# A change to a kernel

A Trainium2 kernel in raw Bass. Each change is traced through the code before it is run; then its result is given, and at the end why.

## The inputs

From the reference program:

~~~python
kernel_name = 'mk_decoder_postln_d4_seqx_r8_a9c818'
~~~

The reference program's inputs, by name, type and shape:

~~~text
x: float32 [16, 64, 128]
ctx_1024: float32 [16, 64, 128]
mask_BxSx1_ff1: float32 [16, 64, 1]
mask_BxS2_bk0: bool [16, 64]
mask_SxS2_bk1: bool [64, 64]
mask_Bx1xSxS2_ik1: int32 [16, 1, 64, 64]
L0_attn_Wq_w: float32 [128, 128]
L0_attn_Wq_b: float32 [128]
L0_attn_Wk_w: float32 [128, 128]
L0_attn_Wk_b: float32 [128]
L0_attn_Wv_w: float32 [128, 128]
L0_attn_Wv_b: float32 [128]
L0_attn_Wo_w: float32 [128, 128]
L0_attn_Wo_b: float32 [128]
L0_attn_Ww_w: float32 [16, 128]
L0_attn_Ww_b: float32 [16]
L0_attn_Wr_w: float32 [16, 128]
L0_attn_Wr_b: float32 [16]
L0_xattn_WQ: float32 [128, 128]
L0_xattn_bQ: float32 [128]
L0_xattn_WK: float32 [128, 128]
L0_xattn_bK: float32 [128]
L0_xattn_WV: float32 [128, 128]
L0_xattn_bV: float32 [128]
L0_xattn_WO: float32 [128, 128]
L0_xattn_bO: float32 [128]
L0_ffn_wqkv: float32 [2, 128, 1536]
L0_ffn_q_scale: float32 [2, 64]
L0_ffn_k_scale: float32 [2, 64]
L0_ffn_wo: float32 [2, 512, 128]
L0_ffn_ln_g: float32 [2, 128]
L0_ffn_ln_b: float32 [2, 128]
L0_ffn_w1: float32 [2, 128, 682]
L0_ffn_b1: float32 [2, 682]
L0_ffn_w2: float32 [2, 341, 128]
L0_ffn_b2: float32 [2, 128]
L1_attn_W_qkv: float32 [384, 128]
L1_xattn_Wq: float32 [128, 128]
L1_xattn_bq: float32 [128]
L1_xattn_Wk: float32 [128, 128]
L1_xattn_bk: float32 [128]
L1_xattn_Wv: float32 [128, 128]
L1_xattn_bv: float32 [128]
L1_xattn_Wo: float32 [128, 128]
L1_xattn_bo: float32 [128]
L1_ffn_scores: float32 [512, 8]
L1_ffn_expert_weights: float32 [512, 2]
L1_ffn_top_experts: int32 [512, 2]
L1_ffn_w1: float32 [128, 1024]
L1_ffn_w2: float32 [1024, 128]
L2_attn_W_in: float32 [128, 128]
L2_attn_b_in: float32 [128]
L2_attn_W_out: float32 [128, 128]
L2_attn_b_out: float32 [128]
L2_attn_decay: float32 []
L2_attn_mix: float32 []
L2_xattn_Wqkv: float32 [128, 384]
L2_xattn_bqkv: float32 [384]
L2_xattn_Wo: float32 [128, 128]
L2_xattn_bo: float32 [128]
L2_ffn_w_router: float32 [16, 128]
L2_ffn_gate_up_proj: float32 [16, 128, 512]
L2_ffn_down_proj: float32 [16, 256, 128]
L2_ffn_w_gate: float32 [256, 128]
L2_ffn_w_up: float32 [256, 128]
L2_ffn_w_down: float32 [128, 256]
L3_attn_W_q: float32 [128, 128]
L3_attn_W_k: float32 [128, 128]
L3_attn_W_v: float32 [128, 128]
L3_attn_W_o: float32 [128, 128]
L3_attn_b_o: float32 [128]
L3_attn_rel_emb: float32 [511, 8]
L3_xattn_Wq: float32 [128, 128]
L3_xattn_Wk: float32 [128, 128]
L3_xattn_Wv: float32 [128, 128]
L3_xattn_Wo: float32 [128, 128]
L3_ffn_Wg: float32 [8, 128]
L3_ffn_W1: float32 [8, 128, 512]
L3_ffn_b1: float32 [8, 512]
L3_ffn_W2: float32 [8, 512, 128]
L3_ffn_b2: float32 [8, 128]
~~~

## The kernel

This version passes the check below. Parts that the changes do not touch are left out, as marked.

~~~python
from contextlib import ExitStack
import numpy as np
import concourse.bass as bass
from concourse import mybir
ALU = mybir.AluOpType
ACT = mybir.ActivationFunctionType
F32 = mybir.dt.float32
I32 = mybir.dt.int32
U8 = mybir.dt.uint8
BF16 = mybir.dt.bfloat16
AX = mybir.AxisListType
P = 128
B, S = 16, 64
TOK = B * S
HALF = TOK // 2
NB = HALF // S
NT = HALF // P
HID = int(P * 4 * 2 / 3)
CH = [(0, 128), (128, 128), (256, HID - 256)]
EPS = 1e-5
BIG = 3e38
NE2, NF2 = 16, 256
NE3, NF3 = 8, 512
ATT = ["x0", "a1", "x1", "x2", "a3", "x3"]
FIRST = [("Aw", 416), ("Ab", 416), ("ident", 128), ("blocks", 128), ("seq_of", 8), ("neghalf", 1)]
REST = [("Ao", 128), ("Abo", 128), ("fold", 64), ("par16", 2), ("par32", 2), ("pair16", 8), ("quad16", 4), ("quad32", 8),
        ("causal", 64), ("not_first", 512), ("down16", 16), ("down8", 8), ("cosq", 64), ("sinq", 64),
        ("cosk", 64), ("sink", 64)]
for _a in ATT:
    REST += [(f"{_a}.q", 128), (f"{_a}.k", 128), (f"{_a}.v", 128), (f"{_a}.o", 128),
             (f"{_a}.bq", 1), (f"{_a}.bk", 1), (f"{_a}.bv", 128), (f"{_a}.bo", 128)]
for _l in range(2):
    REST += [(f"f{_l}.b1a", 3), (f"f{_l}.b1g", 3), (f"f{_l}.b2", 1), (f"f{_l}.g", 1), (f"f{_l}.b", 1),
             (f"f{_l}.qs", 64), (f"f{_l}.ks", 64), (f"f{_l}.qsr", 64), (f"f{_l}.ksr", 64)]
REST += [("ema.in", 128), ("ema.out", 128), ("ema.bin", 1), ("ema.bout", 128),
         ("decay", 1), ("mix", 1), ("e2.r", 16), ("e2.g", 256), ("e2.u", 256), ("e2.d", 256),
         ("e3.r", 8), ("e3.b1", 32), ("e3.b2", 128), ("rel", 64)]
EARLY = []
for _l in range(2):
    EARLY += [(f"f{_l}.wqkv", 1536), (f"f{_l}.wo", 512), (f"f{_l}.w1", 2 * HID), (f"f{_l}.w2", 384)]
EARLY += [("g.w1", 1024), ("g.w2", 1024)]
def columns(names):
    at, n = {}, 0
    for name, w in names:
        at[name] = (n, w)
        n += w
    return at, n
class Tally:
    def __init__(self):
        self.count = {}
    def __call__(self, sem, n=1):
        self.count[id(sem)] = self.count.get(id(sem), 0) + n
        return self.count[id(sem)]
    def now(self, sem):
        return self.count.get(id(sem), 0)
ATT_STEPS = {"project": 0, "kv": -0.01, "scores": 1.91, "turn": 2.92, "values": 3.93, "fold": 5.24,
             "residual": 6.22, "finish": 7.26}
REL_STEPS = {"project": 0, "kv": -0.01, "rel": 1.01, "scores": 4.64, "turn": 5.65, "values": 6.66, "fold": 7.97,
             "residual": 8.95, "finish": 9.99}
TAIL_STEPS = {"back": 0, "residual": 1.0, "finish": 2.72}
EMA_STEPS = {"mix": 0, "inner": 1.01, "back": 2.02, "residual": 3.03, "finish": 4.04}
CONTEXT_EARLY = (3.0, 1.0)
GAP = 1.37
SHIFT = {("dve", "finish"): -0.5, ("dve", "project"): 0.24, ("act", "turn"): -0.03, ("pool", "project"): -0.3,
# ... lines 65 to 82 left out
def lagged(steps, n):
    for i in range(n + len(steps)):
        for lag, step in enumerate(steps):
            if 0 <= i - lag < n:
                yield step, i - lag
LOCAL_STEPS = {"rotate": -0.01, "turn_qk": 0.7, "scores": 2.01, "soft": 3.02, "turn": 4.03, "values": 5.04,
               "out": 6.05, "shift": 6.79, "stats": 8.07, "norm": 9.38, "up": 10.39, "down": 11.4}
BETWEEN_STEPS = {"again": 12.41, "feed": 13.12}
LOCAL_SHIFT = {("dve", "stats"): -0.6, ("dve", "up"): 0.3, ("act", "values"): -0.3, ("pool", "stats"): -0.3}
def local_order(layer, engine):
    steps = LOCAL_STEPS | (BETWEEN_STEPS if layer == 0 else {})
    return [(step, t) for _, step, t in sorted(
        (t + after + LOCAL_SHIFT.get((engine, step), 0), step, t) for step, after in steps.items() for t in range(NT))]
MIX0 = ["project", "scale", "state", "mix"]
def decoder(nc, small, early, xperm, xtok, ctxT, mrow, mcol, mtok, pad_rows, att_rows, ik_rows, exw,
# ... lines 98 to 101 left out
    scratch = nc.dram_tensor("rel_scratch", (NB, P * 512), F32, kind="Internal")
    with ExitStack() as ctx:
        def sb(name, shape, dt=F32):
            return ctx.enter_context(nc.sbuf_tensor(name, shape, dt))
        def sem(name):
            return ctx.enter_context(nc.semaphore(name))
        W = sb("W", [P, width])
        big = sb("big", [P, ewidth + NT * 1024])
        pairs = sb("pairs", [P, 8, HALF])
        X = sb("X", [P, NT, P])
        X1 = sb("X1", [P, NT, P])
        XB = sb("XB", [P, NT, P])
        XT = sb("XT", [P, HALF])
        HT = sb("HT", [P, NB, S])
        CT = sb("CT", [P, HALF])
        Q = sb("Q", [P, NB, 2, S])
        VX = sb("VX", [P, NT, 8, 34])
        VX32 = sb("VX32", [P, NT, 16, 18])
        sm = sb("sm", [P, 4, 512])
        mx = sb("mx", [P, 4, 8])
        pr = sb("pr", [P, 2, 8, 2, S])
        pT = sb("pT", [P, 2, 8, P])
        rs = sb("rs", [P, 2, 8, 2])
        ON = sb("ON", [P, NT, 2, P])
        oT = sb("oT", [P, 2, P])
        cap = sb("cap", [P, 3, NB, S])
        bkm = sb("bkm", [P, 6, 16])
        relp = sb("relp", [P, 8, S])
        rot = sb("rot", [P, 2, 4, S])
        m_row = sb("m_row", [P, NB, S])
        m_col = sb("m_col", [P, NB])
        m_tok = sb("m_tok", [P, NT])
        m_pad = sb("m_pad", [P, NB, S], U8)
        m_att = sb("m_att", [P, S], U8)
        m_ik = sb("m_ik", [P, NB, S], I32)
        ew2 = sb("ew2", [P, NT, 2])
        ew = sb("ew", [P, NT])
        omix = sb("omix", [P, 1])
        res = sb("res", [P, 2, P])
        st = sb("st", [P, 2, 6])
        mv = sb("mv", [P, 2, 2])
        veps = sb("veps", [P, 2, 1])
        rstd = sb("rstd", [P, 2, 1])
        YF = sb("YF", [P, HALF])
        G = sb("G", [P, 4, HALF])
# ... lines 147 to 158 left out
        QM = sb("QM", [P, 4, 2, 2, S])
        PM = sb("PM", [P, 4, 2, P])
        HS = sb("HS", [P, 2, 2, S])
        ss = sb("ss", [P, NT, 16])
        rn = sb("rn", [P, NT, 16])
        def w(name, a=0, b=None):
            o, n = at[name]
            return W[:, o + a:o + (n if b is None else b)]
        def early_w(name, a=0, b=None):
            o, n = eat[name]
            return big[:, o + a:o + (n if b is None else b)]
        M1, M2 = pairs[:, 0:4, :], pairs[:, 4:8, :]
        RAW = big[:, ewidth:ewidth + NT * 1024].rearrange("p (t i n) -> p t i n", t=NT, i=2)
        KT = [pT[:, 1, 0:4, :], pT[:, 1, 4:8, :]]
# ... lines 173 to 175 left out
        VS = G
        RB = [QM[:, 0:2].rearrange("p a b c q -> p (a b c q)"), QM[:, 2:4].rearrange("p a b c q -> p (a b c q)"),
# ... lines 178 to 180 left out
        def room(a, n, pattern, **k):
            return big[:, a:a + n].rearrange(pattern, **k)
        XP = big[:, 7424:7424 + TOK]
        Z = room(512, 832, "p (j n) -> p j n", j=2)
        SQ = room(1536, 512, "p (j n) -> p j n", j=2)
        RN = room(2048, 64, "p (j n) -> p j n", j=2)
        SS = room(2112, 64, "p (j n) -> p j n", j=2)
        SG = room(2176, 64, "p (j n) -> p j n", j=2)
        QK = room(2304, 512, "p (j n) -> p j n", j=2)
        VW = room(2816, 256, "p (j n) -> p j n", j=2)
        VJ = room(3072, 2048, "p (j s n) -> p j s n", j=2, s=8)
        AM = room(5120, 2048, "p (j s n) -> p j s n", j=2, s=8)
        QTp = room(7168, 256, "p (j n) -> p j n", j=2)
        gu_w = room(0, 8192, "p (e n) -> p e n", e=NE2)
        dn_w = room(8192, 4096, "p (e c n) -> p e c n", e=NE2, c=2)
        w1_w = room(0, 4096, "p (e n) -> p e n", e=NE3)
        w2_w = room(4096, 4096, "p (e c n) -> p e c n", e=NE3, c=4)
        bank = [ctx.enter_context(nc.psum_tensor(f"bank{i}", [P, 512], F32)) for i in range(8)]
        S0, S1, T0, T1, F0, F1, OB, YB = bank
        first_in = sem("first_in")
        rest_in = sem("rest_in")
        pool_init = sem("pool_init")
        init_pool = sem("init_pool")
        init_dve = sem("init_dve")
        init_act = sem("init_act")
        turn_done = sem("turn_done")
        go_pe, go_act, go_dve, go_pool = (sem(f"go_{e}") for e in ("pe", "act", "dve", "pool"))
        turn_sems = [turn_done]
        def tsem(name):
            q = sem(name)
            turn_sems.append(q)
            return q
        xp_in, x_in, ctx_in, masks_in, ew_in = (tsem(n) for n in ("xp_in", "x_in", "ctx_in", "masks_in", "ew_in"))
        f0_in, f1_in, g_in, e2_in, e3_in = (tsem(n) for n in ("f0_in", "f1_in", "g_in", "e2_in", "e3_in"))
        rel_stored = [tsem(f"rel_stored{i}") for i in range(2)]
        rel_back = [tsem(f"rel_back{i}") for i in range(4)]
        out_sent = tsem("out_sent")
        dma_sems = turn_sems[1:]
        dve_link, act_link, pool_link = tsem("dve_link"), tsem("act_link"), tsem("pool_link")
        (proj_full, qT_full, state_full, mix_full, qv_full, k_full, scored, turned, valued, folded, y_full,
         x_turned, qk_full, rot_full, shifted, restored, normed, up_full, down_full, rel_full, logit_full,
         choice_full, picked, gate_full, o3_full, v2_full, valued2, b2_full) = (tsem(n) for n in (
             "proj_full", "qT_full", "state_full", "mix_full", "qv_full", "k_full", "scored", "turned",
             "valued", "folded", "y_full", "x_turned", "qk_full", "rot_full", "shifted", "restored", "normed",
             "up_full", "down_full", "rel_full", "logit_full", "choice_full", "picked", "gate_full", "o3_full", "v2_full", "valued2",
             "b2_full"))
        (sig_ready, qT_ready, ot_stored, k_split, exped, pt_ready, o_ready, xt_ready, squared, raw_ready, v2_ready, qm_ready,
         kt_ready, pm_ready, ot_ready, hs_ready, h2_ready, act_ready, yf_ready, rel_ready, choice_ready,
         gt_ready) = (tsem(n) for n in (
             "sig_ready", "qT_ready", "ot_stored", "k_split", "exped", "pt_ready", "o_ready", "xt_ready", "squared", "raw_ready",
             "v2_ready", "qm_ready", "kt_ready", "pm_ready", "ot_ready", "hs_ready", "h2_ready", "act_ready",
             "yf_ready", "rel_ready", "choice_ready", "gt_ready"))
        (z_ready, ss_ready, qk_ready, vw_ready, am_ready, qv_split, capped, mx_ready, centered, on_ready,
         var_ready, x_ready, summed, m2_ready, rotated, zr_ready, sum_ready, x1_ready, back_used, hn_ready, h_ready, rel_added, y_used,
         inp_ready, ema_ready, lg_ready, one_ready, xs_ready, xe_ready, o3_used, gap_ready, acc_ready) = (
# ... lines 236 to 252 left out
        BIASED = ("a0", "x0", "x1", "ema", "x2", "a3")
        LAST_NORM = 12 * NT
        def tile(ap, t):
            return ap[:, t * P:(t + 1) * P]
        def PR(t):
            return pr[:, t % 2, 0:4, :, :].rearrange("p h b k -> p (h b k)")
        def keys(u):
            return pairs[:, 0:4, (u % 4) * P:(u % 4 + 1) * P]
        def bc(ap, shape, dim):
            return ap.unsqueeze(dim).to_broadcast(shape)
# ... lines 263 to 265 left out
            def clear(sems):
                for q in sems:
                    sp.sem_clear(q)
            def go():
                for q in (go_pe, go_act, go_dve, go_pool):
                    sp.sem_inc(q, 1)
# ... lines 272 to 325 left out
        def _(pe):
            due = Tally()
            hold = {}
            def fill(b, used_by):
                if b in hold:
                    pe.wait_ge(*hold[b])
                hold[b] = (used_by, due(used_by))
                return bank[b]
            def end_of_turn():
                pe.drain().then_inc(turn_done, 1)
                hold.clear()
                due.count.clear()
            def start_of_turn():
                pe.wait_ge(go_pe, 1)
                pe.sem_clear(go_pe)
# ... lines 341 to 344 left out
            for step, g in lagged(MIX0, 8):
                j = g % 2
                if step == "project":
                    ps = fill(j, z_ready)
                    mm(ps[:, 0:416], tile(XP, g), w("Aw"), start=True, stop=True).then_inc(proj_full, 1)
                if step == "state":
                    pe.wait_ge(qk_ready, due(qk_ready))
                    pe.transpose(fill(2, qT_ready)[:, 0:P], QK[:, j, 0:P], ident).then_inc(qT_full, 1)
                    pe.wait_ge(vj_ready, due(vj_ready))
                    for h in range(2):
# ... lines 355 to 365 left out
            end_of_turn()
            def x_to_features(src, t, b=6):
                pe.transpose(fill(b, xt_ready)[:, 0:P], src[:, t, :], ident).then_inc(x_turned, 1)
            def chain(*stages):
                at_ = {}
                for name, step, u, t, s_ in chain_order(stages, "pe"):
                    a = att.get(name)
                    if a:
                        wide = a["heads"] == 16
                        V, blk = (VX, 34) if wide else (VX32, 18)
                        src = CT if a["ctx"] else XT
                    if step == "inner":
                        pe.wait_ge(inp_ready, due(inp_ready))
                        mm(fill(4, act_ready)[:, 0:P], w("ema.in"), tile(YF, t), start=True, stop=True).then_inc(up_full, 1)
                    if step == "back":
                        ps = fill(7, y_used)
                        if name == "a0":
                            mm(ps[:, 0:P], tile(OTh, t), w("Ao"), start=True, stop=True).then_inc(y_full, 1)
                        elif name == "ema":
                            pe.wait_ge(ema_ready, due(ema_ready))
                            mm(ps[:, 0:P], tile(G[:, 1, :], t), w("ema.out"), start=True, stop=True).then_inc(y_full, 1)
                        else:
                            pe.transpose(ps[:, 0:P], tile(YF, t), ident).then_inc(y_full, 1)
                    if step == "kv":
                        if a["ctx"]:
                            pe.wait_ge(ctx_in, 16)
                        else:
                            pe.wait_ge(xt_ready, at_["x", t])
                        mm(fill(5, k_split)[:, 0:P], w(f"{name}.k"), tile(src, t), start=True, stop=True).then_inc(k_full, 1)
                        at_["k", u] = due.now(k_split)
                        if s_ == 0:
                            mm(fill(4, qv_split)[:, 0:P], tile(src, t), w(f"{name}.v"), start=True,
                               stop=True).then_inc(qv_full, 1)
                    if step == "project" and s_ == 0:
                        pe.wait_ge(xt_ready, at_["x", t])
                        mm(fill(4, qv_split)[:, 0:P], w(f"{name}.q"), tile(XT, t), start=True,
                           stop=True).then_inc(qv_full, 1)
                        at_["q", t] = due.now(qv_split)
                    if step == "rel":
                        pe.wait_ge(qv_split, at_["q", t])
                        for b in range(2):
                            mm(fill(6 + b, rel_ready)[:, :], Q[:, 2 * t + b, :, :].rearrange("p c q -> p (c q)"),
                               relp[:, :, :].rearrange("p h k -> p (h k)"), start=True, stop=True).then_inc(rel_full, 1)
                    if step == "scores":
                        pe.wait_ge(qv_split, at_["q", t])
                        pe.wait_ge(k_split, at_["k", u])
                        freed = {None: centered, "rel": rel_added}.get(a["mask"], capped)
                        ps = [fill(r, freed) for r in range(2)]
# ... lines 414 to 421 left out
                    if step == "turn":
                        pe.wait_ge(exped, due(exped, 2))
                        for h in range(2):
                            ps = fill(2 + h, pt_ready)
                            for p in range(4):
                                last = pe.transpose(tile(ps, p), pr[:, u % 2, 4 * h + p, :, :].rearrange(
                                    "p b k -> p (b k)"), ident)
                            last.then_inc(turned, 1)
                        at_["p", u] = due.now(pt_ready)
                    if step == "values":
                        pe.wait_ge(pt_ready, at_["p", u])
                        ps = fill(6, on_ready)
                        for p in range(8):
                            last = mm(ps[:, p * blk:(p + 1) * blk], pT[:, u % 2, p, :], V[:, t, 8 * s_ + p, :],
                                      start=True, stop=True)
                        last.then_inc(valued, 1)
                        at_["on", t] = due.now(on_ready)
                    if step == "fold":
                        pe.wait_ge(on_ready, at_["on", t])
                        ps = fill(4, o_ready)
                        for b in range(2):
                            last = mm(ps[:, b * S:(b + 1) * S], ON[:, t, b, :], w("fold"), start=True, stop=True)
                        last.then_inc(folded, 1)
                        at_["o", t] = due.now(o_ready)
                    if step == "residual" and a:
                        pe.wait_ge(o_ready, at_["o", t])
# ... lines 448 to 452 left out
            def first_ffn(l):
# ... lines 454 to 464 left out
                for step, t in local_order(l, "pe"):
# ... lines 466 to 509 left out
                    if step == "shift":
                        pe.wait_ge(x1_ready, o["x", t])
                        pe.transpose(fill(3, hs_ready)[:, 0:P], X1[:, t, :], ident).then_inc(shifted, 1)
                        o["s", t] = due.now(hs_ready)
                    if step == "stats":
                        pe.wait_ge(hs_ready, o["s", t])
                        pe.transpose(fill(3, back_used)[:, 0:P], HS[:, t % 2, :, :].rearrange("p b k -> p (b k)"),
                                     ident).then_inc(restored, 1)
                    if step == "norm":
                        pe.wait_ge(hn_ready, due(hn_ready))
                        pe.transpose(fill(3, h2_ready)[:, 0:P], res[:, t % 2, :], ident).then_inc(normed, 1)
                        o["h2", t] = due.now(h2_ready)
                    if step == "up":
# ... lines 523 to 538 left out
                    if step == "again":
                        pe.wait_ge(yf_ready, o["yf", t])
                        pe.transpose(fill(7, x1_ready)[:, 0:P], tile(YF, t), ident).then_inc(y_full, 1)
                        o["x", t] = due.now(x1_ready)
                    if step == "feed":
# ... lines 544 to 561 left out
            def logits(name, n):
                pe.wait_ge(xt_ready, due.now(xt_ready))
                ps = fill(6, lg_ready)
                for t in range(NT):
                    last = mm(ps[:, t * n:(t + 1) * n], tile(XT, t), w(name), start=True, stop=True)
                last.then_inc(logit_full, 1)
# ... lines 568 to 570 left out
                def up(k):
                    if k == 0:
                        rhs = XT[:, :]
                    else:
                        pe.wait_ge(xe_ready, k)
                        rhs = G[:, k % 2, :]
                    for c in range(2):
                        for i, b in enumerate((4 + c, 2 + c)):
                            ps = fill(b, act_ready if i == 0 else h_ready)
                            lhs = (w("e2.g" if i == 0 else "e2.u", c * P, (c + 1) * P) if k == 0 else
                                   gu_w[:, k - 1, i * NF2 + c * P:i * NF2 + (c + 1) * P])
                            mm(ps[:, :], lhs, rhs, start=True, stop=True).then_inc(up_full, 1)
                    h_at[k] = due.now(h_ready)
                def choose(k):
                    mm(fill(0, xe_ready)[:, :], pick[:, k - 1, :], oneT[:, :], start=True,
                       stop=True).then_inc(picked, 1)
                def down_(k):
                    pe.wait_ge(h_ready, h_at[k])
                    for c in range(2):
                        first, stop = (k == 0 and c == 0), (k == NE2 and c == 1)
                        ps = fill(6, yf_ready) if first else OB
                        lhs = w("e2.d", c * P, (c + 1) * P) if k == 0 else dn_w[:, k - 1, c, :]
                        last = mm(ps[:, :], lhs, sm[:, 2 * (k % 2) + c, :], start=first, stop=stop)
                    if k == NE2:
                        last.then_inc(down_full, 1)
# ... lines 596 to 616 left out
            def top2_ffn():
                logits("e3.r", NE3)
                act_at = {}
                def up(e):
                    for c in range(4):
                        mm(fill(4 + c % 2, act_ready)[:, :], w1_w[:, e, c * P:(c + 1) * P], XT[:, :],
                           start=True, stop=True).then_inc(up_full, 1)
                    act_at[e] = due.now(act_ready)
                def down_(e):
                    pe.wait_ge(act_ready, act_at[e])
                    h = G if e % 2 == 0 else sm
                    ps = fill(2 + e % 2, o3_used)
                    for t in range(NT):
                        for c in range(4):
                            last = mm(tile(ps, t), tile(h[:, c, :], t), w2_w[:, e, c, :],
                                      start=(c == 0), stop=(c == 3))
                    last.then_inc(o3_full, 1)
# ... lines 634 to 637 left out
                for t in range(NT):
                    last = pe.transpose(ps[0:NE3, t * P:(t + 1) * P], gate[:, t, 0:NE3], ident)
                last.then_inc(gate_full, 1)
                pe.wait_ge(*hold[0])
                ps = fill(1, acc_ready)
                for t in range(NT):
                    last = mm(tile(ps, t), tile(gT, t), w("e3.b2")[0:NE3, :], start=True, stop=True)
                last.then_inc(b2_full, 1)
                for e in range(1, NE3 + 1):
                    if e < NE3:
                        up(e)
                    down_(e - 1)
            pe.wait_ge(rest_in, 16)
            pe.wait_ge(init_pool, 1)
            with pe.Fori(0, 2):
                start_of_turn()
                pe.wait_ge(oth_ready, due(oth_ready))
                chain("a0", "x0")
                pe.wait_ge(init_dve, 1)
                pe.wait_ge(init_act, 1)
                first_ffn(0)
                first_ffn(1)
                chain("f1", "a1", "x1")
                gelu_ffn()
                chain("gelu", "ema", "x2")
                top1_ffn()
                chain("top1", "a3", "x3")
# ... lines 665 to 667 left out
        def _(act):
            due = Tally()
            def end_of_turn():
                act.drain().then_inc(turn_done, 1)
                due.count.clear()
            def start_of_turn():
                act.wait_ge(go_act, 1)
                act.sem_clear(go_act)
            def inverse_roots(dst, src):
                act.wait_ge(ss_ready, due(ss_ready))
                act.activation(src, src, ACT.Ln).then_inc(act_link, 1)
                act.wait_ge(act_link, due(act_link))
                act.activation(dst, src, ACT.Exp, scale=-0.5).then_inc(rn_ready, 1)
            act.wait_ge(first_in, 16)
            for step, g in lagged(MIX0, 8):
# ... lines 683 to 696 left out
            def stream_out(t, shifted_too):
                act.wait_ge(x_turned, due(x_turned))
                if shifted_too:
                    src = OB[:, 0:P].rearrange("p (b k) -> p b k", b=2)
                    act.copy(HT[0:S, 2 * t:2 * t + 2, :], src[0:S])
                    act.copy(HT[S:P, 2 * t:2 * t + 2, 1:S], src[S:P, :, 0:S - 1]).then_inc(xt_ready, 1)
                else:
                    act.copy(tile(XT, t), OB[:, 0:P]).then_inc(xt_ready, 1)
            def chain(*stages):
                for name, step, u, t, s_ in chain_order(stages, "act"):
                    a = att.get(name)
                    if step == "inner":
                        act.wait_ge(up_full, due(up_full))
                        act.activation(tile(G[:, 0, :], t), F0[:, 0:P], ACT.Relu, bias=w("ema.bin")).then_inc(act_ready, 1)
                    if step == "kv":
                        act.wait_ge(k_full, due(k_full))
                        quad = w("quad16") if a["heads"] == 16 else w("quad32")
                        for p in range(4):
                            g = 4 * s_ + p
                            last = act.activation(keys(u)[:, p, :], F1[:, 0:P], ACT.Identity,
                                                  bias=bkm[:, a["i"], g:g + 1], scale=quad[:, g:g + 1])
                        last.then_inc(k_split, 1)
                    if step == "rel":
                        for b in (2 * t, 2 * t + 1):
                            act.wait_ge(rel_full, b + 1)
                            if b >= 4:
                                act.wait_ge(rel_stored[b % 2], 16 * ((b - 4) // 2 + 1))
                            act.copy(G[:, b % 4, :], bank[6 + b % 2][:, :]).then_inc(rel_ready, 1)
                    if step == "scores":
# ... lines 726 to 732 left out
                    if step == "turn":
                        for h in range(2):
                            act.wait_ge(turned, due(turned))
                            act.copy(pT[:, u % 2, 4 * h:4 * h + 4, :],
                                     bank[2 + h][:, :].rearrange("p (h n) -> p h n", h=4)).then_inc(pt_ready, 1)
                    if step == "fold":
                        act.wait_ge(folded, due(folded))
                        act.copy(oT[:, t % 2, :], F0[:, 0:P]).then_inc(o_ready, 1)
                    if step == "finish":
                        stream_out(t, name == "x0")
            def output():
                act.wait_ge(down_full, due(down_full))
                act.copy(YF[:, :], OB[:, :]).then_inc(yf_ready, 1)
            def first_ffn(l):
# ... lines 747 to 759 left out
                for step, t in local_order(l, "act"):
# ... lines 761 to 794 left out
                    if step == "shift":
                        act.wait_ge(shifted, due(shifted))
                        src = T1[:, 0:P].rearrange("p (b k) -> p b k", b=2)
                        act.copy(HS[0:S, t % 2, :, :], src[0:S])
                        act.copy(HS[S:P, t % 2, :, 1:S], src[S:P, :, 0:S - 1]).then_inc(hs_ready, 1)
                    if step == "norm":
                        act.wait_ge(normed, due(normed))
# ... lines 802 to 809 left out
                    if step == "down":
                        act.wait_ge(down_full, due(down_full))
                        act.activation(tile(YF, t), OB[:, 0:P], ACT.Identity, bias=w(f"f{l}.b2")).then_inc(yf_ready, 1)
                    if step == "feed":
                        stream_out(t, True)
                due(scored, 2)
            def gelu_ffn():
                for c in range(8):
                    act.wait_ge(up_full, due(up_full))
                    act.activation(G[:, c % 4, :], bank[4 + c % 2][:, :], ACT.Gelu_apprx_tanh).then_inc(act_ready, 1)
                output()
            def top1_ffn():
                def gates(k):
                    for c in range(2):
                        act.wait_ge(up_full, due(up_full))
                        act.activation(sm[:, 2 * (k % 2) + c, :], bank[4 + c][:, :], ACT.Silu).then_inc(act_ready, 1)
                        due(up_full)
# ... lines 827 to 837 left out
            def top2_ffn():
                due(lg_ready)
                def gelus(e):
                    h = G if e % 2 == 0 else sm
                    for c in range(4):
                        act.wait_ge(up_full, due(up_full))
                        act.activation(h[:, c, :], bank[4 + c % 2][:, :], ACT.Gelu,
                                       bias=w("e3.b1", 4 * e + c, 4 * e + c + 1)).then_inc(act_ready, 1)
# ... lines 846 to 848 left out
                act.wait_ge(gate_full, due(gate_full))
                act.copy(gT[:, :], S0[0:NE3, :]).then_inc(gt_ready, 1)
                for e in range(1, NE3):
                    gelus(e)
            act.copy(pick[:, :, :], bc(w("ident")[0:NE2, 0:NE2], [NE2, NE2, P], 2)).then_inc(init_act, 1)
            act.wait_ge(rest_in, 16)
            act.wait_ge(init_pool, 1)
# ... lines 856 to 869 left out
        def _(dve):
            due = Tally()
            def link(ins):
                ins.then_inc(dve_link, 1)
                dve.wait_ge(dve_link, due(dve_link))
            def end_of_turn():
                dve.drain().then_inc(turn_done, 1)
                due.count.clear()
            def start_of_turn():
                dve.wait_ge(go_dve, 1)
                dve.sem_clear(go_dve)
            tt, ts, stt = dve.tensor_tensor, dve.tensor_scalar, dve.scalar_tensor_tensor
            dve.wait_ge(first_in, 16)
            for step, g in lagged(MIX0, 8):
                j = g % 2
                if step == "project":
# ... lines 886 to 891 left out
                    link(dve.tensor_reduce(SS[:, j, :], SQ[:, j, :].rearrange("p (h d) -> p h d", d=8), AX.X,
                                           ALU.add))
                    ts(SS[:, j, :], SS[:, j, :], 1e-24, None, ALU.max).then_inc(ss_ready, 1)
                if step == "scale":
                    dve.wait_ge(rn_ready, g + 1)
                    dve.wait_ge(sig_ready, g + 1)
                    if g >= 2:
                        dve.wait_ge(vj_ready, g - 1)
                        dve.wait_ge(state_full, 2 * g - 2)
                    link(ts(SG[:, j, :], SG[:, j, :], 1.0, None, ALU.add))
                    link(dve.reciprocal(SG[:, j, :], SG[:, j, :]))
                    link(tt(RN[:, j, 0:16], RN[:, j, 0:16], SG[:, j, 16:32], ALU.mult))
# ... lines 904 to 906 left out
                    tt(VW[:, j, :].rearrange("p (h d) -> p h d", d=8),
                       Z[:, j, 256:384].rearrange("p (h d) -> p h d", d=8),
                       bc(SG[:, j, 0:16], [P, 16, 8], 2), ALU.mult).then_inc(vw_ready, 1)
                if step == "state":
                    if g >= 2:
                        dve.wait_ge(mix_full, g - 1)
                    for h in range(2):
                        dve.wait_ge(state_full, 2 * g + h + 1)
                        tt(AM[:, j, 4 * h:4 * h + 4, :], bank[4 + h][:, :].rearrange("p (s n) -> p s n", s=4),
                           bc(w("blocks"), [P, 4, P], 1), ALU.mult).then_inc(am_ready, 1)
            end_of_turn()
            dve.wait_ge(rest_in, 16)
            for name in ATT:
                a = att[name]
                n = a["heads"] // 4
                ts(bkm[:, a["i"], 0:n], w("quad16") if n == 4 else w("quad32"), w(f"{name}.bk"), None, ALU.mult)
            tt(relp[:, :, :], bc(w("rel"), [P, 8, S], 1), bc(w("pair16"), [P, 8, S], 2), ALU.mult)
            for l in range(2):
                for i, (table, scale) in enumerate((("cosq", "qs"), ("sinq", "qsr"), ("cosk", "ks"), ("sink", "ksr"))):
                    tt(rot[:, l, i, :], w(table), w(f"f{l}.{scale}"), ALU.mult)
            ts(w("not_first"), w("not_first"), w("decay"), None, ALU.mult)
            ts(omix[:, :], w("mix"), -1.0, 1.0, ALU.mult, ALU.add).then_inc(init_dve, 1)
            dve.wait_ge(init_dve, 1)
            def stats(src, t):
                link(dve.bn_stats(st[:, t % 2, :], src))
                dve.bn_aggr(mv[:, t % 2, :], st[:, t % 2, :]).then_inc(var_ready, 1)
            def finish(src, t):
                dve.wait_ge(rstd_ready, due(rstd_ready))
                ts(X[:, t, :], src, mv[:, t % 2, 0:1], rstd[:, t % 2, :], ALU.subtract, ALU.mult).then_inc(x_ready, 1)
                due(x_ready)
            def own_norms_done():
                if due.now(x_ready):
                    dve.wait_ge(x_ready, due.now(x_ready))
            def mask_x0():
                dve.wait_ge(masks_in, 16 * 6)
                c0 = cap[:, 0, :, :]
                link(tt(c0, m_row[:, :, :], bc(m_col[:, :], [P, NB, S], 2), ALU.mult))
                link(ts(c0, c0, 0.0, BIG, ALU.is_gt, ALU.mult))
                link(ts(c0, c0, -BIG, 10.0, ALU.add, ALU.mult))
                link(ts(c0, c0, BIG, None, ALU.add))
            def masks_x2_x3():
                c1, c2 = cap[:, 1, :, :], cap[:, 2, :, :]
                link(tt(c1, m_pad[:, :, :], bc(m_att[:, :], [P, NB, S], 1), ALU.max))
                f = sm[:, 0, :].rearrange("p (b k) -> p b k", b=NB)
                link(ts(f, c1, 0.0, BIG, ALU.is_equal, ALU.mult))
                link(stt(c1, c1, -1e9 / att["x2"]["scale"], f, ALU.mult, ALU.add))
                link(ts(f, m_ik[:, :, :], 0.0, -1e9 / att["x3"]["scale"], ALU.is_equal, ALU.mult))
                link(ts(c2, m_ik[:, :, :], 0.0, BIG, ALU.not_equal, ALU.mult))
                link(tt(c2, c2, f, ALU.add))
            def chain(*stages):
# ... lines 957 to 959 left out
                for name, step, u, t, s_ in chain_order(stages, "dve"):
                    a = att.get(name)
                    if a:
                        wide = a["heads"] == 16
                        n = 16 if wide else 8
                        d = n // 2
                        V, blk = (VX, 34) if wide else (VX32, 18)
                        par = w("par16") if wide else w("par32")
                    if step == "mix":
                        dve.wait_ge(xt_ready, XT_BEFORE_EMA - NT + t + 1)
                        x, y = tile(XT, t), tile(YF, t)
                        link(ts(y, x, w("mix"), None, ALU.mult))
                        x, y = (v.rearrange("p (b k) -> p b k", b=2) for v in (x, y))
                        stt(y[:, :, 1:S], x[:, :, 0:S - 1], omix[:, :], y[:, :, 1:S], ALU.mult, ALU.add).then_inc(inp_ready, 1)
                    if step == "inner":
                        dve.wait_ge(act_ready, due(act_ready))
                        dve.tensor_tensor_scan(tile(G[:, 1, :], t), tile(w("not_first"), t), tile(G[:, 0, :], t), 0.0,
                                               ALU.mult, ALU.add).then_inc(ema_ready, 1)
                    if step in ("project", "back") and name in BIASED and s_ == 0:
                        xb_at[name, t] = due(xb_ready)
                    if step == "kv" and s_ == 0:
                        dve.wait_ge(qv_full, due(qv_full))
                        for b in range(2):
                            r = slice(b * S, (b + 1) * S)
                            last = tt(V[r, t, :, b * n:(b + 1) * n], F0[r, 0:P].rearrange("p (h d) -> p h d", d=n),
                                      w(f"{name}.bv")[r].rearrange("p (h d) -> p h d", d=n), ALU.add)
                        last.then_inc(qv_split, 1)
                    if step == "project" and s_ == 0:
                        dve.wait_ge(qv_full, due(qv_full))
                        for c in range(2):
                            last = ts(Q[:, 2 * t:2 * t + 2, c, :], F0[:, 0:P].rearrange("p (b q) -> p b q", b=2),
                                      w(f"{name}.bq"), par[:, c:c + 1], ALU.add, ALU.mult)
                        last.then_inc(qv_split, 1)
                    if step == "scores":
                        if name == "x0" and u == 0:
                            mask_x0()
                        if u % 2 in used:
                            dve.wait_ge(exped, used[u % 2])
                        for b in range(2):
                            slot = 2 * (u % 2) + b
                            dve.wait_ge(scored, due(scored))
                            sc = bank[b][:, :].rearrange("p (h k) -> p h k", h=8)
                            dst = sm[:, slot, :].rearrange("p (h k) -> p h k", h=8)
                            top = mx[:, slot, :]
# ... lines 1004 to 1055 left out
            def first_ffn(l):
                cur = X if l == 0 else XB
                def swapped(t, i):
                    dve.wait_ge(raw_ready, 2 * (NT * l + t) + i + 1)
                    z = RAW[:, t, i, :].rearrange("p (h c d) -> p h c d", h=8, c=2)
                    m = M2[:, (2 * t + i) % 4, :].rearrange("p (h c d) -> p h c d", h=8, c=2)
                    table = rot[:, l, 2 * i + 1, :].rearrange("p (c d) -> p c d", c=2)
                    for c in range(2):
                        last = tt(m[:, :, c, :], z[:, :, 1 - c, :], bc(table[:, c, :], [P, 8, 32], 1), ALU.mult)
                    last.then_inc(m2_ready, 1)
                def rotate(t, i):
                    dve.wait_ge(m1_ready, due(m1_ready))
                    dve.wait_ge(m2_ready, due(m2_ready))
                    tt(RAW[:, t, i, :], M1[:, (2 * t + i) % 4, :], M2[:, (2 * t + i) % 4, :],
                       ALU.add).then_inc(rotated, 1)
# ... lines 1071 to 1081 left out
                dve.wait_ge(summed, due(summed, 2 * NT))
                ts(ss[:, :, :], ss[:, :, :], 1e-24, None, ALU.max).then_inc(ss_ready, 1)
                for step, t in local_order(l, "dve"):
                    if step == "rotate":
# ... lines 1086 to 1129 left out
            def gelu_ffn():
                masks_x2_x3()
                due(act_ready, 8)
                dve.wait_ge(ew_ready, due(ew_ready))
            def choose_first(dst, src, n, table):
                link(dve.tensor_reduce(col[:, 0, :], src, AX.X, ALU.max))
                link(tt(tmp[:, :, 0:n], src, bc(col[:, 0, :], [P, NT, n], 2), ALU.is_equal))
                link(tt(tmp[:, :, 0:n], tmp[:, :, 0:n], bc(table, [P, NT, n], 1), ALU.mult))
                link(dve.tensor_reduce(col[:, 1, :], tmp[:, :, 0:n], AX.X, ALU.max))
                return tt(dst, tmp[:, :, 0:n], bc(col[:, 1, :], [P, NT, n], 2), ALU.is_equal)
            def top1_ffn():
# ... lines 1141 to 1151 left out
                def hidden(k):
                    for c in range(2):
                        dve.wait_ge(act_ready, due(act_ready))
                        dve.wait_ge(up_full, UP_BEFORE_TOP1 + 4 * k + 2 * c + 2)
                        tt(sm[:, 2 * (k % 2) + c, :], bank[2 + c][:, :], sm[:, 2 * (k % 2) + c, :],
                           ALU.mult).then_inc(h_ready, 1)
                def tokens(k):
                    dve.wait_ge(picked, due(picked))
                    tt(G[:, k % 2, :], HT[:, :, :].rearrange("p b k -> p (b k)"), S0[:, :], ALU.mult).then_inc(xe_ready, 1)
                hidden(0)
                dve.wait_ge(xt_ready, XT_BEFORE_EMA + 3 * NT)
# ... lines 1163 to 1203 left out
            XT_BEFORE_EMA = 7 * NT
# ... lines 1205 to 1219 left out
        def _(pool):
            due = Tally()
            def link(ins):
                ins.then_inc(pool_link, 1)
                pool.wait_ge(pool_link, due(pool_link))
            def end_of_turn():
                pool.drain().then_inc(turn_done, 1)
                due.count.clear()
            def start_of_turn():
                pool.wait_ge(go_pool, 1)
                pool.sem_clear(go_pool)
# ... lines 1231 to 1254 left out
            def norms(n=NT):
                for t in range(n):
                    rstds(t)
            def rstds(t):
                pool.wait_ge(var_ready, due(var_ready))
                link(ts(veps[:, t % 2, :], mv[:, t % 2, 1:2], EPS, None, ALU.add))
                tt(rstd[:, t % 2, :], veps[:, t % 2, :], half, ALU.pow).then_inc(rstd_ready, 1)
# ... lines 1262 to 1320 left out
            with pool.Fori(0, 2) as it:
# ... lines 1322 to 1332 left out
                tt(ew[:, :].unsqueeze(2), ew2[:, :, 0:1], ew2[:, :, 1:2], ALU.add).then_inc(ew_ready, 1)
                chain("gelu", "ema", "x2")
                chain("top1", "a3", "x3")
                norms()
                end_of_turn()
def tables():
    r = np.arange(P)
    q = r % S
    k = np.arange(S)
    one_hot = lambda a, n: (a[:, None] == np.arange(n)[None, :])
    half = np.arange(0, S, 2, dtype=np.float32)
    inv = (1.0 / 10000.0 ** (half / S)).astype(np.float32)
    pos = np.arange(S, dtype=np.float32)
    f = pos[:, None] * inv[None, :]
    f = np.concatenate([f, f], -1).astype(np.float64)
    base = (half + 0.4 * S) / (1.4 * S)
    power = (pos - S // 2) / (S // 2)
    scale = base[None, :].astype(np.float64) ** power[:, None]
    scale = np.concatenate([scale, scale], -1)
    sign = np.where(np.arange(S) < S // 2, -1.0, 1.0)[None, :]
    two = lambda a: np.concatenate([a, a], 0)
    c = {
        "ident": np.eye(P), "blocks": (r[:, None] // 8 == r[None, :] // 8), "seq_of": one_hot(r // 16, 8),
        "fold": one_hot(q, S), "par16": one_hot(r // 8 % 2, 2), "par32": one_hot(r // 4 % 2, 2),
        "pair16": one_hot(r // 16, 8), "quad16": one_hot(r % S // 16, 4), "quad32": one_hot(r % S // 8, 8),
        "causal": np.where(q[:, None] >= k[None, :], BIG, -1e30),
        "not_first": np.broadcast_to(np.arange(HALF) % S != 0, (P, HALF)),
        "down16": np.broadcast_to(np.arange(16, 0, -1), (P, 16)), "down8": np.broadcast_to(np.arange(8, 0, -1), (P, 8)),
        "cosq": two(np.cos(f) * scale), "sinq": two(np.sin(f) * scale * sign),
        "cosk": two(np.cos(f) / scale), "sink": two(np.sin(f) / scale * sign),
        "neghalf": np.full((P, 1), -0.5),
    }
    return {n: np.ascontiguousarray(v, dtype=np.float32) for n, v in c.items()}
def pack(names, parts):
    out = np.zeros((P, sum(n for _, n in names)), np.float32)
    a = 0
    for name, n in names:
        v = parts[name]
        out[:v.shape[0], a:a + n] = v
        a += n
    return out
def rows(v):
    return np.broadcast_to(v.reshape(1, -1), (P, v.size))
def chunks(v):
    return v.reshape(-1, P, v.shape[-1]).transpose(1, 0, 2).reshape(P, -1)
def kernel(**inputs):
    import concourse.bacc as bacc
    from concourse.bass_utils import run_bass_kernel_spmd as run
    i = {n: np.asarray(v) for n, v in inputs.items()}
    parts = tables()
    cat = np.concatenate
    parts["Aw"] = cat([i[f"L0_attn_W{n}_w"].T for n in "qkvwr"], 1)
    parts["Ab"] = cat([rows(i[f"L0_attn_W{n}_b"]) for n in "qkvwr"], 1)
    parts["Ao"], parts["Abo"] = i["L0_attn_Wo_w"].T, rows(i["L0_attn_Wo_b"])
    none = np.zeros(P, np.float32)
    qkv1, qkv2, b2 = i["L1_attn_W_qkv"].T, i["L2_xattn_Wqkv"], i["L2_xattn_bqkv"]
    mixed = np.arange(P).reshape(2, 2, 4, 8).transpose(1, 0, 2, 3).reshape(P)
    weights = {
        "x0": [i["L0_xattn_W" + n] for n in "QKVO"] + [i["L0_xattn_b" + n] for n in "QKVO"],
        "a1": [qkv1[:, 0:P], qkv1[:, P:2 * P], qkv1[:, 2 * P:], np.eye(P, dtype=np.float32)] + [none] * 4,
        "x1": [i["L1_xattn_W" + n] for n in "qkvo"] + [i["L1_xattn_b" + n] for n in "qkvo"],
        "x2": [qkv2[:, 0:P][:, mixed], qkv2[:, P:2 * P][:, mixed], qkv2[:, 2 * P:], i["L2_xattn_Wo"], b2[0:P][mixed],
               b2[P:2 * P][mixed], b2[2 * P:], i["L2_xattn_bo"]],
        "a3": [i["L3_attn_W_" + n] for n in "qkvo"] + [none] * 3 + [i["L3_attn_b_o"]],
        "x3": [i["L3_xattn_W" + n].T for n in "qkvo"] + [none] * 4,
    }
    for a, (q, k, v, o, bq, bk, bv, bo) in weights.items():
        parts.update({f"{a}.q": q, f"{a}.k": k, f"{a}.v": v, f"{a}.o": o, f"{a}.bq": bq[:, None],
                      f"{a}.bk": bk[:, None], f"{a}.bv": rows(bv), f"{a}.bo": rows(bo)})
    swap = cat([np.arange(S // 2, S), np.arange(S // 2)])
    fill = np.zeros(3 * P - HID, np.float32)
    for l in range(2):
        b1 = i["L0_ffn_b1"][l]
        w2 = cat([i["L0_ffn_w2"][l], np.zeros((3 * P - HID, P), np.float32)], 0)
        parts.update({
            f"f{l}.b1a": cat([b1[:HID], fill]).reshape(3, P).T, f"f{l}.b1g": cat([b1[HID:], fill]).reshape(3, P).T,
            f"f{l}.b2": i["L0_ffn_b2"][l][:, None], f"f{l}.g": i["L0_ffn_ln_g"][l][:, None],
            f"f{l}.b": i["L0_ffn_ln_b"][l][:, None],
            f"f{l}.qs": rows(i["L0_ffn_q_scale"][l]), f"f{l}.ks": rows(i["L0_ffn_k_scale"][l]),
# ... lines 1412 to 1414 left out
    parts.update({
# ... lines 1416 to 1419 left out
        "e2.d": chunks(i["L2_ffn_w_down"].T), "e3.r": i["L3_ffn_Wg"].T,
        "e3.b1": i["L3_ffn_b1"].reshape(NE3 * 4, P).T, "e3.b2": i["L3_ffn_b2"],
        "rel": np.tile(i["L3_attn_rel_emb"][0:S].T, (16, 1)),
    })
# ... lines 1424 to 1444 left out
    for n, a in arrays.items():
        arrays[n] = a = np.ascontiguousarray(a)
        args.append(nc.dram_tensor(n, a.shape, mybir.dt.from_np(a.dtype), kind="ExternalInput").ap())
    y = nc.dram_tensor("y", (B, S, P), F32, kind="ExternalOutput").ap()
# ... lines 1449 to 1452 left out
~~~

## The check

Each version is built for the chip and then run in the instruction-level simulator with its race detector on. The run must end, and the outputs must be finite and agree with the reference within bounds. A version can fail by a data race, a semaphore race, a deadlock, NaN or inf, wrong values, a read of memory that it has not written, or a refusal by the build. The simulator fills memory that was never written with NaN and refuses most reads of bytes that still belong to an earlier tile.

## Change 1, to the kernel above

~~~diff
--- before.py
+++ after.py
@@ -23,7 +23,7 @@
 NE3, NF3 = 8, 512
 ATT = ["x0", "a1", "x1", "x2", "a3", "x3"]
 FIRST = [("Aw", 416), ("Ab", 416), ("ident", 128), ("blocks", 128), ("seq_of", 8), ("neghalf", 1)]
-REST = [("Ao", 128), ("Abo", 128), ("fold", 64), ("par16", 2), ("par32", 2), ("pair16", 8), ("quad16", 4), ("quad32", 8),
+REST = [("Ao", 128), ("Abo", 128), ("fold", 64), ("par16", 2), ("par32", 2), ("pair16", 8), ("pair32", 16),
         ("causal", 64), ("not_first", 512), ("down16", 16), ("down8", 8), ("cosq", 64), ("sinq", 64),
         ("cosk", 64), ("sink", 64)]
 for _a in ATT:
@@ -127,6 +127,10 @@
         cap = sb("cap", [P, 3, NB, S])
         bkm = sb("bkm", [P, 6, 16])
         relp = sb("relp", [P, 8, S])
+        quad16 = sb("quad16", [P, 4])
+        quad32 = sb("quad32", [P, 8])
+        mixed = sb("mixed", [P, 3, P])
+        x2b = sb("x2b", [P, 2])
         rot = sb("rot", [P, 2, 4, S])
         m_row = sb("m_row", [P, NB, S])
         m_col = sb("m_col", [P, NB])
@@ -203,6 +207,8 @@
         init_pool = sem("init_pool")
         init_dve = sem("init_dve")
         init_act = sem("init_act")
+        mixed_ready = sem("mixed_ready")
+        mixed_full = sem("mixed_full")
         turn_done = sem("turn_done")
         go_pe, go_act, go_dve, go_pool = (sem(f"go_{e}") for e in ("pe", "act", "dve", "pool"))
         turn_sems = [turn_done]
@@ -391,14 +397,14 @@
                             pe.wait_ge(ctx_in, 16)
                         else:
                             pe.wait_ge(xt_ready, at_["x", t])
-                        mm(fill(5, k_split)[:, 0:P], w(f"{name}.k"), tile(src, t), start=True, stop=True).then_inc(k_full, 1)
+                        mm(fill(5, k_split)[:, 0:P], w(f"{name}.k") if wide else mixed[:, 2, :], tile(src, t), start=True, stop=True).then_inc(k_full, 1)
                         at_["k", u] = due.now(k_split)
                         if s_ == 0:
                             mm(fill(4, qv_split)[:, 0:P], tile(src, t), w(f"{name}.v"), start=True,
                                stop=True).then_inc(qv_full, 1)
                     if step == "project" and s_ == 0:
                         pe.wait_ge(xt_ready, at_["x", t])
-                        mm(fill(4, qv_split)[:, 0:P], w(f"{name}.q"), tile(XT, t), start=True,
+                        mm(fill(4, qv_split)[:, 0:P], w(f"{name}.q") if wide else mixed[:, 1, :], tile(XT, t), start=True,
                            stop=True).then_inc(qv_full, 1)
                         at_["q", t] = due.now(qv_split)
                     if step == "rel":
@@ -432,7 +438,8 @@
                         pe.wait_ge(pt_ready, at_["p", u])
                         ps = fill(6, on_ready)
                         for p in range(8):
-                            last = mm(ps[:, p * blk:(p + 1) * blk], pT[:, u % 2, p, :], V[:, t, 8 * s_ + p, :],
+                            last = mm(ps[:, p * blk:(p + 1) * blk], pT[:, u % 2, p, :],
+                                      V[:, t, p if wide else 8 * (p // 4) + 4 * s_ + p % 4, :],
                                       start=True, stop=True)
                         last.then_inc(valued, 1)
                         at_["on", t] = due.now(on_ready)
@@ -648,6 +655,10 @@
                         up(e)
                     down_(e - 1)
             pe.wait_ge(rest_in, 16)
+            pe.wait_ge(mixed_ready, 1)
+            for j, name in enumerate(("x2.bq", "x2.bk")):
+                last = mm(S0[:, j:j + 1], mixed[:, 0, :], w(name), start=True, stop=True)
+            last.then_inc(mixed_full, 1)
             pe.wait_ge(init_pool, 1)
             with pe.Fori(0, 2):
                 start_of_turn()
@@ -710,7 +721,7 @@
                         act.activation(tile(G[:, 0, :], t), F0[:, 0:P], ACT.Relu, bias=w("ema.bin")).then_inc(act_ready, 1)
                     if step == "kv":
                         act.wait_ge(k_full, due(k_full))
-                        quad = w("quad16") if a["heads"] == 16 else w("quad32")
+                        quad = quad16 if a["heads"] == 16 else quad32
                         for p in range(4):
                             g = 4 * s_ + p
                             last = act.activation(keys(u)[:, p, :], F1[:, 0:P], ACT.Identity,
@@ -916,10 +927,19 @@
                            bc(w("blocks"), [P, 4, P], 1), ALU.mult).then_inc(am_ready, 1)
             end_of_turn()
             dve.wait_ge(rest_in, 16)
+            for j, name in enumerate(("ident", "x2.q", "x2.k")):
+                last = dve.tensor_copy(mixed[:, j, :].rearrange("p (s r n) -> p s r n", s=2, r=2),
+                                       w(name).rearrange("p (r s n) -> p s r n", r=2, s=2))
+            last.then_inc(mixed_ready, 1)
+            dve.wait_ge(mixed_full, 1)
+            link(dve.tensor_copy(x2b[:, :], S0[:, 0:2]))
+            link(tt(quad16[:, :], w("pair16", 0, 4), w("pair16", 4, 8), ALU.add))
+            link(tt(quad32[:, :], w("pair32", 0, 8), w("pair32", 8, 16), ALU.add))
             for name in ATT:
                 a = att[name]
                 n = a["heads"] // 4
-                ts(bkm[:, a["i"], 0:n], w("quad16") if n == 4 else w("quad32"), w(f"{name}.bk"), None, ALU.mult)
+                ts(bkm[:, a["i"], 0:n], quad16[:, :] if n == 4 else quad32[:, :],
+                   w(f"{name}.bk") if n == 4 else x2b[:, 1:2], None, ALU.mult)
             tt(relp[:, :, :], bc(w("rel"), [P, 8, S], 1), bc(w("pair16"), [P, 8, S], 2), ALU.mult)
             for l in range(2):
                 for i, (table, scale) in enumerate((("cosq", "qs"), ("sinq", "qsr"), ("cosk", "ks"), ("sink", "ksr"))):
@@ -988,7 +1008,7 @@
                         dve.wait_ge(qv_full, due(qv_full))
                         for c in range(2):
                             last = ts(Q[:, 2 * t:2 * t + 2, c, :], F0[:, 0:P].rearrange("p (b q) -> p b q", b=2),
-                                      w(f"{name}.bq"), par[:, c:c + 1], ALU.add, ALU.mult)
+                                      w(f"{name}.bq") if wide else x2b[:, 0:1], par[:, c:c + 1], ALU.add, ALU.mult)
                         last.then_inc(qv_split, 1)
                     if step == "scores":
                         if name == "x0" and u == 0:
@@ -1354,7 +1374,7 @@
     c = {
         "ident": np.eye(P), "blocks": (r[:, None] // 8 == r[None, :] // 8), "seq_of": one_hot(r // 16, 8),
         "fold": one_hot(q, S), "par16": one_hot(r // 8 % 2, 2), "par32": one_hot(r // 4 % 2, 2),
-        "pair16": one_hot(r // 16, 8), "quad16": one_hot(r % S // 16, 4), "quad32": one_hot(r % S // 8, 8),
+        "pair16": one_hot(r // 16, 8), "pair32": one_hot(r // 8, 16),
         "causal": np.where(q[:, None] >= k[None, :], BIG, -1e30),
         "not_first": np.broadcast_to(np.arange(HALF) % S != 0, (P, HALF)),
         "down16": np.broadcast_to(np.arange(16, 0, -1), (P, 16)), "down8": np.broadcast_to(np.arange(8, 0, -1), (P, 8)),
@@ -1386,13 +1406,12 @@
     parts["Ao"], parts["Abo"] = i["L0_attn_Wo_w"].T, rows(i["L0_attn_Wo_b"])
     none = np.zeros(P, np.float32)
     qkv1, qkv2, b2 = i["L1_attn_W_qkv"].T, i["L2_xattn_Wqkv"], i["L2_xattn_bqkv"]
-    mixed = np.arange(P).reshape(2, 2, 4, 8).transpose(1, 0, 2, 3).reshape(P)
     weights = {
         "x0": [i["L0_xattn_W" + n] for n in "QKVO"] + [i["L0_xattn_b" + n] for n in "QKVO"],
         "a1": [qkv1[:, 0:P], qkv1[:, P:2 * P], qkv1[:, 2 * P:], np.eye(P, dtype=np.float32)] + [none] * 4,
         "x1": [i["L1_xattn_W" + n] for n in "qkvo"] + [i["L1_xattn_b" + n] for n in "qkvo"],
-        "x2": [qkv2[:, 0:P][:, mixed], qkv2[:, P:2 * P][:, mixed], qkv2[:, 2 * P:], i["L2_xattn_Wo"], b2[0:P][mixed],
-               b2[P:2 * P][mixed], b2[2 * P:], i["L2_xattn_bo"]],
+        "x2": [qkv2[:, 0:P], qkv2[:, P:2 * P], qkv2[:, 2 * P:], i["L2_xattn_Wo"], b2[0:P], b2[P:2 * P], b2[2 * P:],
+               i["L2_xattn_bo"]],
         "a3": [i["L3_attn_W_" + n] for n in "qkvo"] + [none] * 3 + [i["L3_attn_b_o"]],
         "x3": [i["L3_xattn_W" + n].T for n in "qkvo"] + [none] * 4,
     }
~~~

### Trace

1. Hunks in order.
- REST drops `quad16`/`quad32` (12 columns) and gains `pair32` (16): W grows by 4 columns.
- New SBUF tensors: `quad16` [P,4], `quad32` [P,8], `mixed` [P,3,P], `x2b` [P,2].
- New semaphores `mixed_ready`, `mixed_full`, outside `turn_sems`.
- PE `kv` and `project`: for non-wide attention the stationary operand becomes `mixed[:, 2, :]` or `mixed[:, 1, :]`.
- PE `values`: V slot changes from `8 * s_ + p` to `p if wide else 8 * (p // 4) + 4 * s_ + p % 4`.
- PE prologue: two one-column matmuls into S0 (bank 0).
- ACT `kv`: `quad` comes from the new tensors.
- DVE prologue: three permuting copies, copy of S0 to `x2b`, two adds, `bkm` from the new operands.
- DVE `project`: bias `x2b[:, 0:1]` when not wide.
- Host: `pair32` table added; the x2 columns and biases are no longer permuted.

2. Is the on-chip permutation the removed host one? The host had `np.arange(P).reshape(2, 2, 4, 8).transpose(1, 0, 2, 3)`: new position (s, r, n) takes old channel (r, s, n), n running over 32. The copy writes `"p (s r n) -> p s r n"` from `"p (r s n) -> p s r n"`, so `mixed[32..63]` takes channels 64..95 and `mixed[64..95]` takes 32..63. It is the same permutation. `mixed[:,1,:]` and `mixed[:,2,:]` therefore equal the old x2.q and x2.k.

3. Are the biases permuted alike? A matmul gives `lhsT.T @ rhs`, as the Trainium skill's TensorE page states. With `mixed[:, 0, :]` holding the permuted identity, output row m is bias[mixed[m]]. Both matmuls have start=True in bank 0, columns 0 and 1. By the skill's PSUM page a starting matmul clears bits and not data, so column 0 survives. Biases equal the old ones.

4. Do the quad tables agree? `pair16` is r//16==c over 8 columns; columns 0..3 plus 4..7 give r%64//16==c, the old `quad16`. `pair32` columns 0..7 plus 8..15 give r%64//8==c, the old `quad32`. Row 70: r//8=8, column 8, added into column 0; old: 6//8=0. Equal. The slices have widths 4 and 8, matching the outputs.

5. Handshake. DVE waits `rest_in`, copies three times, increments `mixed_ready` once; PE waits 1, issues two matmuls, increments `mixed_full` once; DVE waits 1 and reads S0. Each wait has one source and no clear, and PE reaches its wait without needing anything from DVE beyond this point. Could they wait on each other? DVE's copies need only `rest_in`, and PE's wait on `init_pool` comes after `mixed_full`. No cycle in printed lines.

6. Can PE overwrite S0 while DVE copies it to `x2b`? The next printed PE use of bank 0 is x0's `scores`, after `pe.wait_ge(qv_split, at_["q", t])`. That increment comes from DVE's `project`, issued after `link(dve.tensor_copy(x2b...))`, whose link waits for completion. Closed. In the other direction, could an earlier reader of bank 0 remain? MIX0 frees it by `z_ready` from DVE, whose drain precedes the copies; further ACT reads there are in omitted lines.

7. Who writes the quads before ACT reads them? DVE, linked, before `bkm` is written. ACT reads `bkm` in the same instruction as `quad`, so whatever orders `bkm` also orders the quads; that wait is in omitted ACT lines (856 to 869). `x2b` is linked before `bkm` and before the loop. The new operands include SBUF pointer scalars and one PSUM input to a DVE copy, which are legal.

8. Growth per partition is 398 floats plus 4 columns, 1608 bytes; tensors on lines 147 to 158 are omitted, so no total can be formed.

9. Does the new V index suit q and k that are still permuted? First the slot layout. For 16 heads, `quad16` group g keeps rows 16g.. and 64+16g.., pairs g and 4+g. V slot p holds channels 16p.., since DVE writes `F0[r, 0:P].rearrange("p (h d) -> p h d", d=n)` in order. A passing wide case with V slot p makes probability slot p mean half p//4, group p%4. The score lines themselves are omitted, but this correspondence follows from the printed wide case.

10. For 32 heads, group g = 4*s_ + p%4 and half p//4 select position 64*(p//4) + 8*(4*s_ + p%4). As (s, r, n) that is s=p//4, r=s_, n=8*(p%4). Its original channel under the permutation is 64*s_ + 32*(p//4) + 8*(p%4), which is V slot 8*s_ + p: exactly the old index. The old pair of permutation and index fits together.

11. The new index by hand:
- s_=0, p=0: scores of pair 0, V slot 0. Match.
- s_=0, p=4: position 64, original channel 32, pair 4; V slot is 8*1+0+0=8. Mismatch.
- s_=0, p=7: pair 7, V slot 11.
- s_=1, p=0: position 32, original channel 64, pair 8; V slot 4.
- s_=1, p=7: pair 15, V slot 15. Match.
Slots 4..7 and 8..11 are exchanged. The new formula would suit unpermuted q and k, but both remain permuted.

12. Does anything else undo this? `x2.v` is unpermuted, `x2.o` is unchanged, and the V writer is unchanged. The evacuation into ON is in omitted, untouched lines, so it still places block p of pass s_ where pair 8*s_+p belonged. Half the x2 head pairs thus combine their own probabilities with another pair's values, which so land in the wrong channels. Even near-uniform probabilities would leave the values in exchanged channels before the output projection. All slots of VX32 used are written ones, so the results stay finite.

13. Weighing: no printed line opens a race, a cycle or an unwritten read; the handshake and S0 reuse close. The exchanged V slots occur on every schedule, in every x2 tile, and flow through the residual into x2's normalised output and all later layers. The forecast is finite values that differ from the reference beyond its bounds.

Verdict before the run: it gives wrong values (chance of passing: 4 in 100).

### Result

The version failed with a data race.

~~~text
RaceCondition: Single-core race (core 0)
READ(quad16) without proper synchronization with prior op WRITE(quad16) which is DVE instruction #85, but this READ is only synchronized with DVE instructions through #83.
Prior Instruction I-4371 : DVE TensorTensor wait:S[dve_link]>=1 out=[dt.float32@quad16_set:[[4, 128], [1, 4]]] in=[dt.float32@W_set+1421:[[8854, 128], [1, 4]], dt.float32@W_set+1425:[[8854, 128], [1, 4]]] op=AluOpType.add  update:S[dve_link]++1
Current Instruction I-4375 : DVE TensorScalarPtr wait:S[dve_link]>=3 out=[dt.float32@bkm_set:[[96, 128], [1, 4]]] in=[dt.float32@quad16_set:[[4, 128], [1, 4]], dt.float32@W_set+2814:[[8854, 128], [1, 1]]] op0=AluOpType.mult reverse0=False op1=AluOpType.bypass reverse1=False apply_transpose=False is_tensor_scalar_addr=False is_scalar_tensor_tensor=False is_tensor_tensor_scan=False negate_second_output=False 
~~~

## Trying a fix

The multiply into `bkm` reads `quad16` after waiting for `dve_link` at 3, but is ordered only through DVE #83, while the `quad16` add is #85. The added `link(...)` calls stand after the setup's `end_of_turn()`, whose `due.count.clear()` restarts their targets at 1, 2 and 3. `dve_link` still holds the setup loop's count, or is cleared as one of `turn_sems` at an unordered time, so those waits prove nothing. `x2b` and `quad32` share the slip. A semaphore outside `turn_sems` must follow the last of the three writes. Moving them before `end_of_turn()` would draw the PE handshake into the turn. Separately, steps 9 to 11 hold: permuted q and k need V slot `8 * s_ + p`; the changed index is a second fault.

~~~diff
--- before.py
+++ after.py
@@ -210,4 +210,5 @@
         mixed_ready = sem("mixed_ready")
         mixed_full = sem("mixed_full")
+        quads_ready = sem("quads_ready")
         turn_done = sem("turn_done")
         go_pe, go_act, go_dve, go_pool = (sem(f"go_{e}") for e in ("pe", "act", "dve", "pool"))
@@ -440,5 +441,5 @@
                         for p in range(8):
                             last = mm(ps[:, p * blk:(p + 1) * blk], pT[:, u % 2, p, :],
-                                      V[:, t, p if wide else 8 * (p // 4) + 4 * s_ + p % 4, :],
+                                      V[:, t, 8 * s_ + p, :],
                                       start=True, stop=True)
                         last.then_inc(valued, 1)
@@ -933,7 +934,8 @@
             last.then_inc(mixed_ready, 1)
             dve.wait_ge(mixed_full, 1)
-            link(dve.tensor_copy(x2b[:, :], S0[:, 0:2]))
-            link(tt(quad16[:, :], w("pair16", 0, 4), w("pair16", 4, 8), ALU.add))
-            link(tt(quad32[:, :], w("pair32", 0, 8), w("pair32", 8, 16), ALU.add))
+            dve.tensor_copy(x2b[:, :], S0[:, 0:2])
+            tt(quad16[:, :], w("pair16", 0, 4), w("pair16", 4, 8), ALU.add)
+            tt(quad32[:, :], w("pair32", 0, 8), w("pair32", 8, 16), ALU.add).then_inc(quads_ready, 1)
+            dve.wait_ge(quads_ready, 1)
             for name in ATT:
                 a = att[name]
~~~

`quads_ready` starts at zero, is raised once by the last of three independent DVE writes and is never cleared, so its wait covers `x2b`, `quad16` and `quad32` before `bkm` reads them. No added operation touches `dve_link` between turns. With the old V slot, each printed value path equals the passing kernel's. One more semaphore should fit. The remaining risk is a left-out ACT wait or bank 0 reader, or space; those look small. Chance of passing: 89 in 100.

The patched version passed the check.

The pass confirms that one never-cleared semaphore behind the last of the three setup writes orders `x2b`, `quad16` and `quad32`, and that V slot `8 * s_ + p` gives accepted values; the patched version was not run on a chip. The patch cures the fault. It gives up the changed V index, which no run tested alone. The on-chip permutation and table sums stay. No other printed `link` call stands between `end_of_turn()` and the next turn.

## Why change 1 failed

Rule, from code and message: a wait orders a write only if increments made before that write cannot meet its count. MIX0 alone increments `dve_link` on at least four printed links per group, 32 over eight groups, and the DVE passes no `start_of_turn()` before the new calls. The passing kernel before the change called no `link` there; its setup ended with `init_dve`, which is outside `turn_sems`.

The V index follows a second rule: a slot must name the channels from which its scores came. While q and k stay permuted, that is `8 * s_ + p`, as before the change.

On a chip this pair is unclear: the Trainium skill's VectorE page says a same-engine read can be stale, yet one intervening op removed it, and the quad32 add intervenes. By the printed code the 3 left in `due` would also raise the thresholds of the looped waits, likely stopping the first or the second turn, as the left-out clear falls after or before the three increments (not run).

The trace in hindsight. Step 6 went wrong with "whose link waits for completion", and step 7 repeated it with "DVE, linked, before `bkm` is written" and with its claim that `x2b` is linked before `bkm`. Both took `link` as a fence without working out its threshold. Step 5 counted only `mixed_ready` and `mixed_full`. Three printed places show the fault: `tsem("dve_link")`, `due.count.clear()`, and the hunk's context with `end_of_turn()` above the new calls and no wait on `go_dve` between. Step 13's "no printed line opens a race" is therefore false, and its denial of "a cycle" overlooks the looped waits that the three added counts raise.

The exchanged V slots of steps 9 to 11 are a second fault by the printed index arithmetic. The first run stopped before its values were compared, and the patched version returns to the old slot, so no run showed the wrong values. The 1608 bytes of step 8 recount correctly.

To carry over. When a change adds calls to a counting wait helper after its count is reset, check that the semaphore itself has been cleared, and that clear waited for, before the first new increment; otherwise old increments can meet the wait.
